# A change to a kernel

A Trainium2 kernel in Tile. Each change is traced through the code before it is run; then its result is given, and at the end why.

## The inputs

From the reference program:

~~~python
kernel_name = 'mk_seq_preln_d4_jaxref_r8_2510c3'
~~~

The reference program's inputs, by name, type and shape:

~~~text
L0_attn_hidden_states: float32 [8, 512, 128]
L0_attn_Wq: float32 [128, 128]
L0_attn_Wk: float32 [128, 128]
L0_attn_Wv: float32 [128, 128]
L0_attn_Wo: float32 [128, 128]
L0_ffn_Wv: float32 [128, 128]
L0_ffn_bv: float32 [128]
L0_ffn_Wg: float32 [8, 128]
L0_ffn_bg: float32 [8]
L0_ffn_Wp: float32 [8, 8, 128]
L0_ffn_alpha: float32 []
L0_ffn_g_r: float32 [8]
L0_ffn_b_r: float32 [8]
L0_ffn_g_c: float32 [8]
L0_ffn_b_c: float32 [8]
L0_ffn_W1: float32 [8, 32, 128]
L0_ffn_b1: float32 [8, 32]
L0_ffn_W2: float32 [8, 128, 32]
L0_ffn_b2: float32 [8, 128]
L1_attn_Wq: float32 [128, 128]
L1_attn_Wk: float32 [128, 128]
L1_attn_Wv: float32 [128, 128]
L1_attn_Wo: float32 [128, 128]
L1_attn_bo: float32 [128]
L1_attn_Wf: float32 [8, 64]
L1_attn_bf: float32 [64]
L1_ffn_router_w: float32 [16, 128]
L1_ffn_gate_up_proj: float32 [16, 128, 256]
L1_ffn_down_proj: float32 [16, 128, 128]
L1_ffn_shared_gate_w: float32 [512, 128]
L1_ffn_shared_up_w: float32 [512, 128]
L1_ffn_shared_down_w: float32 [128, 512]
L2_attn_WQ: float32 [128, 128]
L2_attn_WK: float32 [128, 128]
L2_attn_WV: float32 [128, 128]
L2_ffn_expert_sel: float32 [32, 128]
L2_ffn_keys: float32 [32, 128, 64]
L2_ffn_values: float32 [32, 64, 128]
L3_attn_norm1_w: float32 [128]
L3_attn_norm2_w: float32 [128]
L3_attn_dw_kernel: float32 [128, 1, 4]
L3_attn_dw_bias: float32 [128]
L3_attn_pw_w: float32 [128, 128]
L3_attn_pw_b: float32 [128]
L3_attn_x_proj_w: float32 [104, 8]
L3_attn_dt_proj_w: float32 [8, 8]
L3_attn_dt_proj_b: float32 [8]
L3_attn_A_log: float32 [16, 48]
L3_attn_out_proj_w: float32 [128, 128]
L3_attn_out_proj_b: float32 [128]
L3_attn_gate_w: float32 [256, 128]
L3_attn_up_w: float32 [256, 128]
L3_attn_down_w: float32 [128, 256]
L3_ffn_W_fc: float32 [512, 128]
L3_ffn_W_proj: float32 [128, 512]
~~~

## The kernel

This version passes the check below. Parts that the changes do not touch are left out, as marked.

~~~python
from contextlib import ExitStack
from fractions import Fraction
import concourse.bass as bass
import concourse.tile as tile
from concourse import mybir
from concourse._compat import with_exitstack
from concourse.masks import make_identity
F32 = mybir.dt.float32
BF16 = mybir.dt.bfloat16
AF = mybir.ActivationFunctionType
ALU = mybir.AluOpType
AX = mybir.AxisListType
PSUM = bass.MemoryType.PSUM
P = 128
NB = 8
S = 512
C = S // P
D = 128
T = NB * C
NH = 16
HD = 8
# ... lines 22 to 26 left out
def _spikes(steps=5, keep=0.9, level=1.0):
    keep, level = Fraction(str(keep)), Fraction(str(level))
    stretches = [(None, None, Fraction(0), Fraction(0), 0, 0)]
    for _ in range(steps):
        split = []
        for lo, hi, a, b, last, n in stretches:
            a, b = keep * a + 1, keep * b - last * level
            at = (level - b) / a
            if lo is None or at > lo:
                split.append((lo, at if hi is None else min(at, hi), a, b, 0, n))
            if hi is None or at < hi:
                split.append((at if lo is None else max(at, lo), hi, a, b, 1, n + 1))
        stretches = split
    stretches.sort(key=lambda s: (s[0] is not None, s[0] or 0))
# ... lines 41 to 46 left out
def eight_layers(ctx: ExitStack, tc: tile.TileContext, w: dict, out: bass.AP):
    nc = tc.nc
    const = ctx.enter_context(tc.tile_pool(name="const", bufs=1))
# ... lines 50 to 53 left out
    early = first_weights.enter_context(tc.tile_pool(name="early", bufs=1))
    ident = const.tile([P, P], F32, tag="ident", name="ident")
    make_identity(nc, ident)
# ... lines 57 to 62 left out
    def groups(name, n, size):
        t = const.tile([P, n], F32, tag=name, name=name)
        nc.gpsimd.memset(t, 1.0)
        nc.gpsimd.affine_select(
            out=t, in_=t, compare_op=ALU.is_ge, fill=0.0, base=0,
            pattern=[[-size, n]], channel_multiplier=1,
        )
        nc.gpsimd.affine_select(
            out=t, in_=t, compare_op=ALU.is_ge, fill=0.0, base=size - 1,
            pattern=[[size, n]], channel_multiplier=-1,
        )
        return t
    hm = groups("hm", NH, HD)
    pm = groups("pm", 2, 64)
    rev = const.tile([P, 32], F32, tag="rev", name="rev")
    nc.gpsimd.iota(
        rev, pattern=[[-1, 32]], base=32, channel_multiplier=0, allow_small_or_imprecise_dtypes=True
    )
    X = [xpool.tile([P, C, D], F32, tag=f"x{b}", name=f"x{b}") for b in range(NB)]
# ... lines 82 to 88 left out
    def load_later(name, shape, src):
        t = (early if name == "L1_ffn_router_w" else const).tile(shape, F32, tag=name, name=name)
        later.append((t, src))
# ... lines 92 to 99 left out
    a0 = {k: square(f"L0_attn_{k}") for k in ("Wq", "Wk", "Wv")}
# ... lines 101 to 116 left out
    f0_W2 = load("L0_ffn_W2", [P, 2, D], w["L0_ffn_W2"].rearrange("(k p) d -> p k d", p=P))
    f0_b2 = load("L0_ffn_b2", [P, D], w["L0_ffn_b2"])
    load_x(3)
    a1 = {k: square(f"L1_attn_{k}") for k in ("Wq", "Wk", "Wv", "Wo")}
    a1_bo = across("L1_attn_bo", D)
# ... lines 122 to 132 left out
    f1_sd = load_later(
        "L1_ffn_shared_down_w", [P, 4, D],
# ... lines 135 to 139 left out
    f2_v = load_later(
        "L2_ffn_values", [P, 16, D],
# ... lines 142 to 149 left out
    a3_ob = across("L3_attn_out_proj_b", D, load_later)
    a3_g = load_later("L3_attn_gate_w", [P, 256], w["L3_attn_gate_w"])
    a3_u = load_later("L3_attn_up_w", [P, 256], w["L3_attn_up_w"])
    a3_d = load_later(
        "L3_attn_down_w", [P, 2, D], w["L3_attn_down_w"].rearrange("(k p) d -> p k d", p=P)
# ... lines 155 to 158 left out
    a3_xc = load_later("L3_attn_x_proj_c", [P, 3, HD], w["L3_attn_x_proj_c"])
    a3_A = load_later("L3_attn_A_log", [P, 4, 3], w["L3_attn_A_log"])
    f3_fc = load_later("L3_ffn_W_fc", [P, 512], w["L3_ffn_W_fc"])
    f3_pr = load_later(
        "L3_ffn_W_proj", [P, 4, D], w["L3_ffn_W_proj"].rearrange("(k p) d -> p k d", p=P)
# ... lines 164 to 166 left out
    W = 192
    outside = const.tile([P, C], F32, tag="outside", name="outside")
    def banding(band):
        nc.gpsimd.memset(band, D**-0.5)
        for c in range(C):
            off = lo[c] - P * c
            nc.gpsimd.affine_select(
                out=band[:, c], in_=band[:, c], compare_op=ALU.is_ge, fill=0.0, base=32 + off,
                pattern=[[1, W]], channel_multiplier=-1,
            )
            nc.gpsimd.affine_select(
                out=band[:, c], in_=band[:, c], compare_op=ALU.is_ge, fill=0.0, base=31 - off,
                pattern=[[-1, W]], channel_multiplier=1,
# ... lines 180 to 182 left out
    def cols(c):
        return slice(c * P, (c + 1) * P)
    def stats(b, mv, x=None):
        x = X[b] if x is None else x
# ... lines 187 to 190 left out
    def inv_sqrt(src, eps, scale=1.0):
# ... lines 192 to 195 left out
        nc.vector.reciprocal(r, sd)
        return r
    def flipped(src, ps, dst, scale=None):
        for c in range(C):
            nc.tensor.transpose(ps[:, c, :], src[:, c, :], ident)
        flat = ps.rearrange("p c t -> p (c t)")
        if scale is None:
            nc.scalar.copy(dst, flat)
        else:
            nc.scalar.activation(dst, flat, AF.Copy, scale=scale)
    def l0_l1_ffn():
        E = 8
        E1 = 16
        NS = T + E1
        I32 = mybir.dt.int32
        U32 = mybir.dt.uint32
        ROOM = NB * S
        rows_in = dram.tile([E1 * ROOM + NS * P, D], F32, tag="f1_in", name="f1_in")
        rows_out = dram.tile([NS * P, D], F32, tag="f1_out", name="f1_out")
# ... lines 215 to 217 left out
        with ExitStack() as es:
            hold = es.enter_context(tc.tile_pool(name="h1", bufs=1))
            ps = es.enter_context(tc.tile_pool(name="a0p", bufs=2, space=PSUM))
# ... lines 221 to 225 left out
            nc.gpsimd.iota(
                free, pattern=[[ROOM, E1]], base=0, channel_multiplier=0,
# ... lines 228 to 231 left out
            before = hold.tile([P, P], F32, tag="before", name="before")
            nc.gpsimd.memset(before, 1.0)
            nc.gpsimd.affine_select(
                out=before, in_=before, compare_op=ALU.is_gt, fill=0.0, base=0,
                pattern=[[1, P]], channel_multiplier=-1,
# ... lines 237 to 239 left out
            def mm_tile():
                return ps.tile([P, S], F32, tag="mm", name="mm")
            def mm_four():
                return mm_tile().rearrange("p (c d) -> p c d", c=C)
            def two(name):
                return ps.tile([P, 2, S], F32, tag="two", name=name)
            def quad(q):
                return slice(32 * q, 32 * q + 32)
            def tiles(b):
                return slice(b * C, (b + 1) * C)
            def normal(b, mv, pool, tag="xn"):
                r = pool.tile([P, C], F32, tag="rstd", name="rstd", bufs=3)
                nc.gpsimd.tensor_scalar(r, mv[:, tiles(b), 1], 1e-5, None, ALU.add)
                nc.gpsimd.tensor_tensor(r, r, minus_half[:, 0:C], ALU.pow)
                yield True
                xn = pool.tile([P, C, D], F32, tag=tag, name=tag, bufs=3 if tag == "xn" else 2)
                for c in range(C):
                    nc.vector.scalar_tensor_tensor(
                        xn[:, c, :], X[b][:, c, :], mv[:, b * C + c, 0:1],
                        r[:, c : c + 1].to_broadcast([P, D]), ALU.subtract, ALU.mult,
# ... lines 260 to 262 left out
                flipped(xn, mm_four(), xT)
                yield xn, xT
            def shared(b):
# ... lines 266 to 270 left out
                for k in range(4):
                    gu = two("gu")
                    for i, m in enumerate((f1_sg, f1_su)):
                        nc.tensor.matmul(gu[:, i, :], m[:, cols(k)], xT, start=True, stop=True)
# ... lines 275 to 277 left out
                    if prev is not None:
# ... lines 279 to 283 left out
                nc.scalar.copy(oT, acc)
                yield True
                tr = mm_four()
                for c in range(C):
                    nc.tensor.transpose(tr[:, c, :], oT[:, cols(c)], ident)
                nc.vector.tensor_tensor(X[b], X[b], tr, ALU.add)
                yield True
            def step(gens):
                for g in list(gens):
                    if next(g, None) is None:
                        gens.remove(g)
# ... lines 295 to 298 left out
            experts2 = [in_turn([shared(b) for b in (NB - 3, NB - 2)])]
            with ExitStack() as es1:
                keep = es1.enter_context(tc.tile_pool(name="a0k", bufs=1))
                work = es1.enter_context(tc.tile_pool(name="a0", bufs=1))
                m4 = keep.tile([P, 4], F32, tag="m4", name="m4")
# ... lines 304 to 316 stand in the diff
                )
                row = keep.tile([P, 8], F32, tag="row", name="row")
                nc.vector.tensor_reduce(
                    row[:, 0:4], by_row.rearrange("p (m r) -> p r m", r=4)[:, :, 0:3], AX.X, ALU.add
                )
                to_all = keep.tile([P, 4, P], BF16, tag="to_all", name="to_all")
                nc.vector.tensor_copy(to_all, row[:, 0:4].unsqueeze(2).to_broadcast([P, 4, P]))
                nc.vector.tensor_reduce(
                    row, by_row.rearrange("p (m e) -> p e m", e=8)[:, :, 0:3], AX.X, ALU.add
                )
                identb = keep.tile([P, P], BF16, tag="identb", name="identb")
                nc.vector.tensor_copy(identb, ident)
                maxima = [keep.tile([P, C, 4, 32], BF16, tag=f"mx{i}", name=f"mx{i}") for i in range(2)]
                for m in maxima:
                    nc.gpsimd.memset(m, 0.0)
                sel = keep.tile([P, 4, 32], BF16, tag="sel", name="sel")
                for k in range(2):
                    nc.vector.tensor_copy(
# ... lines 335 to 341 stand in the diff
                def pieces(x, rest, at, shown=None):
                    for k in range(3):
                        p = at(k)
                        nc.vector.tensor_copy(p, x if shown is None else shown(x))
                        if k < 2:
                            if shown is not None:
# ... lines 348 to 350 left out
                def flipped_pieces(src, dst):
                    ps_b = ps.tile([P, C, P], BF16, tag="mm", name="mmb")
                    for c in range(C):
                        nc.tensor.transpose(ps_b[:, c, :], src[:, c, :], identb)
                    nc.scalar.copy(dst, ps_b.rearrange("p c t -> p (c t)"))
                sa = keep.tile([P, 1], F32, tag="sa", name="sa")
                nc.scalar.activation(sa, f0_al, AF.Sigmoid)
                gs = keep.tile([P, 2, E], F32, tag="gs", name="gs")
                nc.gpsimd.tensor_scalar(gs, f0_g, 1.0 / E, None, ALU.mult)
                wf = keep.tile([P, 4, 64], F32, tag="wf", name="wf")
                nc.vector.tensor_tensor(
                    wf, a1_Wf.unsqueeze(1).to_broadcast([P, 4, 64]),
                    m4.unsqueeze(2).to_broadcast([P, 4, 64]), ALU.mult,
                )
                bf3 = keep.tile([P, 3, 64], BF16, tag="bf3", name="bf3")
                left = keep.tile([P, P], F32, tag="left", name="left")
                pieces(a1_bf, left[:, 0:64], lambda k: bf3[:, k])
                own_bf = left[:, 0:64]
                nc.vector.tensor_scalar(own_bf, bf3[:, 0], by_row[:, 0:1], None, ALU.mult)
                for k in (1, 2):
                    nc.vector.scalar_tensor_tensor(
                        own_bf, bf3[:, k], by_row[:, k : k + 1], own_bf, ALU.mult, ALU.add
                    )
                bf4 = keep.tile([P, 4, 64], BF16, tag="bf4", name="bf4")
# ... lines 375 to 377 left out
                nc.vector.tensor_reduce(row[:, 0:1], by_row[:, 0:3], AX.X, ALU.add)
                nc.vector.tensor_copy(row3, row[:, 0:1].to_broadcast([P, P]))
                b2 = keep.tile([P, D], BF16, tag="b2", name="b2")
                nc.gpsimd.memset(b2, 0.0)
                b3 = keep.tile([P, 3, D], BF16, tag="b3", name="b3")
# ... lines 383 to 390 stand in the diff
                    for got in normal(b, mv0, work):
                        yield True
                    xT = got[1]
                    mm = mm_tile()
                    nc.tensor.matmul(mm, a0["Wq"], xT, start=True, stop=True)
                    qT = work.tile([P, S], F32, tag="qT", name="qT", bufs=2)
                    nc.scalar.activation(qT, mm, AF.Copy, scale=HD**-0.5)
                    mm = mm_tile()
                    nc.tensor.matmul(mm[:, 0:P], a0["Wk"], xT[:, 0:P], start=True, stop=True)
                    nc.tensor.matmul(mm[:, P : 2 * P], xT[:, 0:P], a0["Wv"], start=True, stop=True)
                    kb = work.tile([P, 4, P], F32, tag="kb", name="kb", bufs=2)
                    nc.vector.tensor_tensor(
# ... lines 403 to 415 stand in the diff
                    for c in range(C):
                        halves = [two("sc").rearrange("p i (r k) -> p (i r) k", k=P) for i in range(2)]
                        for q in range(4):
                            nc.tensor.matmul(
                                halves[q // 2][:, 4 * (q % 2) : 4 * (q % 2) + 4, :],
                                qT[quad(q), cols(c)], kb[quad(q)], start=True, stop=True,
                            )
                        for i in range(2):
                            sm = work.tile([P, 8, P], F32, tag="sm", name="sm", bufs=2)
                            nc.scalar.copy(sm, halves[i])
                            nc.gpsimd.affine_select(
                                out=sm, in_=sm, compare_op=ALU.is_ge, fill=-1e30, base=0,
                                pattern=[[0, 8], [-1, P]], channel_multiplier=1,
                            )
                            nc.vector.tensor_reduce(
                                mf[:, c, 2 * i : 2 * i + 2],
                                sm.rearrange("p (q r) k -> p q r k", q=2), AX.X, ALU.max, negate=True,
# ... lines 433 to 439 left out
                    ready[b] = qT, kb, vq, mxT
                    yield True
                sums_of = {}
                def exps(b, r):
                    qT, kb, vq, mxT = ready[b]
                    halves = [two("sT") for i in range(2)]
                    for k, (lhs, rhs) in enumerate(((kb, qT), (to_all, mxT))):
                        for q in range(4):
                            nc.tensor.matmul(
                                halves[q // 2][:, q % 2, :], lhs[quad(q), r, :], rhs[quad(q)],
                                start=(k == 0), stop=(k == 1),
# ... lines 451 to 457 stand in the diff
                            out=e4, in_=e4, compare_op=ALU.is_ge, fill=0.0, base=0,
                            pattern=[[0, 8], [1, P]], channel_multiplier=-1,
# ... lines 460 to 483 stand in the diff
                    nc.vector.tensor_tensor(X[b], X[b], pr, ALU.add)
                    stats(b, mv1)
                    gates.append(experts(b))
                    yield True
                def first_max(sc, last, E=E):
                    m = work.tile([P, C], F32, tag="oh_m", name="oh_m", bufs=2)
                    nc.vector.tensor_reduce(m, sc, AX.X, ALU.max)
                    eq = work.tile([P, C, E], F32, tag=f"oh_eq{E}", name="oh_eq", bufs=2)
                    nc.vector.tensor_tensor(eq, sc, m.unsqueeze(2).to_broadcast([P, C, E]), ALU.is_equal)
# ... lines 493 to 496 left out
                    nc.vector.tensor_reduce(f, eq, AX.X, ALU.max)
                    oh = work.tile([P, C, E], F32, tag=f"oh{E}", name="oh", bufs=4)
                    nc.vector.tensor_tensor(oh, eq, f.unsqueeze(2).to_broadcast([P, C, E]), ALU.is_equal)
# ... lines 500 to 502 left out
                def experts(b):
                    for got in normal(b, mv1, work):
                        yield True
                    xT = got[1]
                    mm = mm_tile()
# ... lines 508 to 511 left out
                    rp = mm_tile()[:, 0 : C * 72].rearrange("p (c f) -> p c f", c=C)
                    for c in range(C):
                        nc.tensor.matmul(rp[:, c, :], v[:, cols(c)], f0_Wgp, start=True, stop=True)
# ... lines 515 to 518 left out
                    sq = work.tile([P, C, 64], F32, tag="sq", name="sq")
                    nc.scalar.activation(sq, rp[:, :, 8:72], AF.Square)
                    yield True
                    nc.vector.tensor_reduce(
                        rc[:, 1], sq.rearrange("p c (e k) -> p c e k", e=E), AX.X, ALU.add
# ... lines 524 to 530 left out
                    nc.vector.tensor_reduce(m, v3, AX.X, ALU.add)
# ... lines 532 to 537 left out
                    nc.vector.tensor_reduce(rs, s2, AX.X, ALU.add)
# ... lines 539 to 552 left out
                    m2, oh2 = first_max(s, True)
                    w2 = work.tile([P, C], F32, tag="w2", name="w2", bufs=2)
                    nc.vector.tensor_tensor(w2, m2, m1, ALU.subtract)
# ... lines 556 to 560 left out
                    nc.vector.reciprocal(w1, w1)
# ... lines 562 to 574 left out
                    for k in range(2):
                        mm = mm_tile()
                        nc.tensor.matmul(mm, f0_W1[:, cols(k)], v, start=True, stop=True)
                        h = work.tile([P, S], F32, tag="h0", name="h0", bufs=2)
                        nc.scalar.activation(h, mm, AF.Silu, bias=f0_b1[:, k : k + 1])
                        hs.append(h)
                    yield True
                    sp = [mm_tile() for k in range(2)]
                    for k in range(2):
                        nc.tensor.matmul(
                            sp[k], sel[quad(k)].rearrange("p e i -> p (e i)"), wT[quad(k)],
# ... lines 586 to 590 left out
                    o = mm_tile()
# ... lines 592 to 596 left out
                    o = mm_four()
                    for c in range(C):
                        nc.tensor.transpose(o[:, c, :], v[:, cols(c)], ident)
                    nc.vector.tensor_tensor(X[b], X[b], o, ALU.add)
                    stats(b, mv2)
                    linear.append(features(b))
                    yield True
                def features(b):
                    for got in normal(b, mv2, work):
                        yield True
                    xT = got[1]
                    qk = []
                    for k in ("Wk", "Wq"):
                        mm = mm_tile()
                        nc.tensor.matmul(mm, a1[k], xT, start=True, stop=True)
                        t = work.tile([P, S], F32, tag=k, name=k)
                        nc.scalar.copy(t, mm)
                        qk.append(t)
                    kT, qT = qk
                    nc.gpsimd.tensor_tensor(X[b], X[b], a1_bo.unsqueeze(1).to_broadcast([P, C, D]), ALU.add)
                    yield True
# ... lines 618 to 625 stand in the diff
                        for k in range(2):
                            for q in range(4):
                                nc.tensor.matmul(
                                    halves[q // 2][:, q % 2, k, :], row3[quad(q)], bf4[quad(q)],
                                    start=True, stop=False,
                                )
                            for q in range(4):
                                nc.tensor.matmul(
                                    halves[q // 2][:, q % 2, k, :], kT[quad(q), cols(2 * cc + k)],
                                    wf[quad(q)].rearrange("p h f -> p (h f)"), start=False, stop=True,
                                )
                        here = kf[:, 2 * cc : 2 * cc + 2]
# ... lines 638 to 643 left out
                    qf = work.tile([P, 4, 2, S], F32, tag="qf", name="qf")
                    for i in range(2):
                        halves = [two("qq") for j in range(2)]
                        for q in range(4):
                            nc.tensor.matmul(
                                halves[q // 2][:, q % 2], wf[quad(q), 2 * i : 2 * i + 2, :], qT[quad(q)],
                                start=True, stop=True,
                            )
                        for j in range(2):
                            nc.scalar.activation(
# ... lines 654 to 692 stand in the diff
                    nc.vector.tensor_tensor(X[b], X[b], pr, ALU.add)
                    stats(b, mv3)
                    routers.append(router(b))
                    yield True
                def router(b):
                    for got in normal(b, mv3, work, "xr"):
                        yield True
                    xn, xT = got
                    nc.sync.dma_start(xT_d[b], xT)
                    lp = mm_four()[:, :, 0:E1]
                    for c in range(C):
                        nc.tensor.matmul(lp[:, c, :], xT[:, cols(c)], f1_rt, start=True, stop=True)
                    lg = work.tile([P, C, E1], F32, tag="lg", name="lg")
                    nc.scalar.copy(lg, lp)
                    yield True
                    m, oh = first_max(lg, True, E1)
                    nc.vector.tensor_copy(chosen[:, tiles(b)], oh)
# ... lines 710 to 714 left out
                    nc.vector.reciprocal(sg, sg)
                    nc.vector.tensor_tensor(xn, xn, sg.unsqueeze(2).to_broadcast([P, C, D]), ALU.mult)
                    both = mm_tile()[:, 0 : 2 * C * E1].rearrange("p (i c e) -> p i c e", i=2, c=C)
                    for i, m in enumerate((before, every)):
                        nc.tensor.matmul(
                            both[:, i], m, chosen[:, tiles(b)], start=True, stop=True
                        )
                    counts = work.tile([P, 2, C, E1], F32, tag="counts", name="counts")
                    nc.scalar.copy(counts, both)
                    both = counts
                    at = work.tile([P, C, E1], F32, tag="at", name="at")
                    for c in range(C):
                        nc.vector.tensor_tensor(at[:, c], both[:, 0, c], free, ALU.add)
                        nc.vector.tensor_tensor(free, free, both[:, 1, c], ALU.add)
                    yield True
                    nc.vector.tensor_tensor(at, at, chosen[:, tiles(b)], ALU.mult)
                    nc.vector.tensor_reduce(place[:, tiles(b)], at, AX.X, ALU.add)
                    nc.vector.tensor_copy(to[:, tiles(b)], place[:, tiles(b)])
# ... lines 733 to 743 left out
                early, tails, gates, linear, routers = [], [], [], [], []
                waiting = {}
                t = -LEAD
                while t < N * NB or waiting or early or tails or gates or linear or routers:
                    if (t + LEAD) % N == 0 and (t + LEAD) // N < NB:
                        early.append(scores((t + LEAD) // N))
                    if 0 < t <= 10:
# ... lines 751 to 757 stand in the diff
                        nc.sync.dma_start(*later.pop(0))
                    b, s = divmod(t, N)
                    r = s // 2
                    if s % 2 == 0:
                        if 0 <= b < NB:
# ... lines 763 to 774 stand in the diff
                    else:
                        step(early)
                        step(tails)
                        step(gates)
# ... lines 779 to 785 stand in the diff
                assert not later
            with ExitStack() as es1:
                work = es1.enter_context(tc.tile_pool(name="f1", bufs=2))
                keep = es1.enter_context(tc.tile_pool(name="f1k", bufs=1))
                slot = keep.tile([P, NS], F32, tag="slot", name="slot")
                nc.gpsimd.iota(
                    slot, pattern=[[P, NS]], base=0, channel_multiplier=0,
# ... lines 793 to 795 left out
                nc.gpsimd.iota(
                    first, pattern=[[ROOM, E1]], base=0, channel_multiplier=0,
# ... lines 798 to 815 left out
                nc.vector.tensor_reduce(who, ends, AX.X, ALU.add)
# ... lines 817 to 824 left out
                nc.vector.tensor_reduce(start, ends, AX.X, ALU.add)
# ... lines 826 to 833 left out
                def fetch(k):
                    xg = work.tile([P, 4, D], F32, tag="xg", name="xg", bufs=6)
# ... lines 836 to 841 left out
                    for i in range(4):
                        r = nc.s_assert_within(
                            of[i], 0, P * (E1 - 1),
                            skip_runtime_bounds_check_because="the expert's number is clamped",
# ... lines 846 to 848 left out
                        wt.append(t)
# ... lines 850 to 854 left out
                step(experts2)
# ... lines 856 to 862 left out
                by = keep.tile([P, T], F32, tag="by", name="by")
                nc.vector.tensor_reduce(by, moves, AX.X, ALU.add)
                nc.vector.tensor_tensor(place, place, by, ALU.add)
                nc.vector.tensor_copy(back_at, place)
                while experts1:
                    step(experts1)
                for _ in range(4):
                    step(experts2)
                def turned(k):
                    if k + AHEAD < NS // 4:
                        fetch(k + AHEAD)
                    xg, wt = slots.pop(k)
                    xgT = work.tile([P, 4, P], F32, tag="xgT", name="xgT")
                    flipped(xg, mm_four(), xgT.rearrange("p j t -> p (j t)"))
                    return xgT, wt
                ahead = turned(0)
                for k in range(NS // 4):
# ... lines 880 to 893 left out
                    step(experts2)
                    y = ps.tile([P, S], F32, tag=f"o{k % 2}", name="y", bufs=1)
                    for j in range(4):
                        nc.tensor.matmul(
                            y[:, cols(j)], act[:, j, :], wt[j][:, 2 * P :], start=True, stop=True
                        )
                    ys = work.tile([P, 4, D], F32, tag="ys", name="ys", bufs=3)
                    nc.vector.tensor_copy(ys, y.rearrange("p (j d) -> p j d", j=4))
                    nc.sync.dma_start(rows_out[here, :].rearrange("(j p) d -> p j d", p=P), ys)
    def l2_attn_l3_attn():
# ... lines 904 to 907 left out
        with ExitStack() as es:
            keep = es.enter_context(tc.tile_pool(name="a3k", bufs=1))
            work = es.enter_context(tc.tile_pool(name="a3", bufs=2))
            ps = es.enter_context(tc.tile_pool(name="a3m", bufs=2, space=PSUM))
# ... lines 912 to 914 left out
            def mm_tile():
                return ps.tile([P, S], F32, tag="mm", name="mm")
            def mm_four():
                return mm_tile().rearrange("p (c d) -> p c d", c=C)
            def tiles(b):
                return slice(b * C, (b + 1) * C)
            def rstd_of(mv, b, start=False):
                if start:
                    return inv_sqrt(mv[:, tiles(b), 1], eps5)
                r = work.tile([P, C], F32, tag="rstd", name="rstd", bufs=3)
                nc.vector.tensor_scalar(r, mv[:, tiles(b), 1], 1e-5, None, ALU.add)
                nc.gpsimd.tensor_tensor(r, r, minus_half[:, 0:C], ALU.pow)
                return r
            def normal(b, mv, r, xn, x=None, engine=nc.vector):
                x = X[b] if x is None else x
# ... lines 930 to 934 left out
            def step(gens):
                for g in list(gens):
                    if next(g, None) is None:
                        gens.remove(g)
# ... lines 939 to 941 left out
            wd = keep.tile([P, 2, NH, HD], F32, tag="wd", name="wd")
# ... lines 943 to 947 left out
            wk = keep.tile([P, 4, D], F32, tag="wk", name="wk")
            m4 = keep.tile([P, 4], F32, tag="m4", name="m4")
# ... lines 950 to 952 left out
            wc = keep.tile([P, G, 4, HD], F32, tag="wc", name="wc")
            sum_k = keep.tile([P, 2, 4, HD], F32, tag="sum_k", name="sum_k")
            def weights():
                for i, src in enumerate((a3_xp[:, 0:8], a3_dp)):
                    nc.gpsimd.tensor_tensor(
                        wd[:, i], src.unsqueeze(1).to_broadcast([P, NH, HD]),
                        hm.unsqueeze(2).to_broadcast([P, NH, HD]), ALU.mult,
# ... lines 960 to 962 left out
                mm = mm_tile()
                nc.tensor.transpose(mm[:, 0:P], w2[:, 0], ident)
                nc.scalar.copy(wdT, mm[:, 0:P])
                yield True
                mm = mm_tile()
# ... lines 968 to 970 left out
                mm = mm_tile()
                nc.tensor.matmul(mm[:, 0:P], wdT, w2[:, 1], start=True, stop=True)
                for dst, src in ((wdd, mm[:, 0:P]), (turn, ident)):
                    for i in range(2):
                        nc.scalar.copy(
# ... lines 976 to 984 left out
                nc.gpsimd.tensor_tensor(m4, hm[:, 0:4], hm[:, 4:8], ALU.add)
                nc.gpsimd.tensor_tensor(m4, m4, hm[:, 8:12], ALU.add)
                nc.gpsimd.tensor_tensor(m4, m4, hm[:, 12:16], ALU.add)
# ... lines 988 to 990 left out
                m16 = groups("m16", HD, 16)
                nc.gpsimd.tensor_tensor(n4, m16[:, 0:4], m16[:, 4:8], ALU.add)
                yield True
                for g in range(G):
                    for i in range(2):
                        nc.gpsimd.tensor_tensor(
                            wb[:, g, i],
                            a3_xp[:, 8 + 16 * g : 24 + 16 * g].unsqueeze(1).to_broadcast([P, 4, 16]),
                            m4.unsqueeze(2).to_broadcast([P, 4, 16]), ALU.mult,
# ... lines 1000 to 1003 left out
                    nc.gpsimd.tensor_tensor(
                        wc[:, g], a3_xc[:, g, :].unsqueeze(1).to_broadcast([P, 4, HD]),
                        n4.unsqueeze(2).to_broadcast([P, 4, HD]), ALU.mult,
# ... lines 1007 to 1009 left out
                for i in range(2):
                    nc.gpsimd.tensor_tensor(
                        sum_k[:, i, :, 4 * i : 4 * i + 4],
                        m4.unsqueeze(2).to_broadcast([P, 4, 4]),
# ... lines 1014 to 1021 left out
            def prepare(b, fine=False):
# ... lines 1023 to 1025 left out
                nc.gpsimd.tensor_tensor(rr, rr, mv3[:, tiles(b), 1], ALU.mult)
                nc.gpsimd.tensor_scalar(rr, rr, 1e-6, None, ALU.add)
                nc.gpsimd.tensor_tensor(rr, rr, minus_half[:, 0:C], ALU.pow)
                xn = work.tile([P, C, D], F32, tag="x1", name="x1", bufs=NB)
# ... lines 1030 to 1032 left out
                u = work.tile([P, C, D], F32, tag="u", name="u")
                nc.gpsimd.tensor_tensor(u, xn, rr.unsqueeze(2).to_broadcast([P, C, D]), ALU.mult)
                nc.gpsimd.tensor_tensor(xn, xn, a3_ob.unsqueeze(1).to_broadcast([P, C, D]), ALU.add)
# ... lines 1036 to 1038 left out
                flipped(u, mm_four(), up[:, 3:], scale=a3_n1)
                yield True
                mm = mm_tile()
# ... lines 1042 to 1048 left out
                mm = mm_tile()
                nc.tensor.matmul(mm, turn, xh, start=True, stop=True)
                xt = work.tile([P, S], F32, tag="xt", name="xt", bufs=1)
                nc.scalar.copy(xt, mm)
                mm = mm_tile()
# ... lines 1054 to 1083 left out
                dt_d, du_d = (
                    dram.tile([Q, HD, 4, S], F32, tag=k, name=k, bufs=3) for k in ("dt_d", "du_d")
# ... lines 1086 to 1118 left out
            with ExitStack() as es2:
                ffn = es2.enter_context(tc.tile_pool(name="f2", bufs=2))
# ... lines 1121 to 1236 left out
                def banded(b):
# ... lines 1238 to 1344 left out
                    rd = ffn.tile([P, C], F32, tag="rd", name="rd")
# ... lines 1346 to 1381 left out
                def add_up():
                    b, j, act, acc = sums.pop(0)
                    nc.tensor.matmul(acc, f2_v[:, j, :], act, start=(j == 0), stop=(j == J - 1))
                    if j == J - 1:
                        side.append(give_back(b, acc))
# ... lines 1387 to 1428 left out
            with ExitStack() as es2:
# ... lines 1430 to 1438 left out
                def give():
                    b, q, g, hs, xk = made.pop(0)
                    if g == 0:
                        zs[q] = ps3.tile([P, 2, S], F32, tag="Z", name="Z", bufs=1)
                    for j in range(4):
                        for i in range(2):
                            half = slice(64 * i, 64 * i + 64)
                            nc.tensor.matmul(
                                zs[q][32 * j : 32 * j + 32, i, :], wcf[half, g, :],
                                hs[j // 2][half, j % 2, :], start=(g == 0), stop=(g == G - 1),
                            )
                    if g < G - 1:
                        return
                    z = zs.pop(q)
                    zx = scan.tile([P, 2, S], F32, tag=f"zx{q}", name=f"zx{q}", bufs=1)
                    nc.vector.tensor_tensor(zx, z, xk.unsqueeze(1).to_broadcast([P, 2, S]), ALU.mult)
                    zs["x", q] = zx
                    if q == Q - 1:
                        side.append(project(b, [zs["x", k] for k in range(Q)]))
# ... lines 1458 to 1717 left out
~~~

## The check

Each version is built for the chip and then run in the instruction-level simulator with its race detector on. The run must end, and the outputs must be finite and agree with the reference within bounds. A version can fail by a data race, a semaphore race, a deadlock, NaN or inf, wrong values, a read of memory that it has not written, or a refusal by the build. The simulator fills memory that was never written with NaN and refuses most reads of bytes that still belong to an earlier tile. Tile gives a tile its slot at its first write; tiles of one tag take their slots in the order in which the code first writes them, while other ready work may be reordered; a deadlock over slots is found when the kernel is built. The race detector takes semaphore waits and drains, with what follows from them, as order. Queue order serves between TensorE's matmuls and transposes, except in the row-tile case below; on another engine it does not order a compute instruction's write after an earlier compute instruction's read, whatever the distance. It also counts as data races, when nothing orders them, two engines on one PSUM bank and 32-partition quadrant, reads included; two matmuls from different row tiles of one tiling mode into one bank and quadrant; and two Pool instructions in which different Q7 cores both read or both write the same 16 partitions, the cores being counted from each operand's start partition. A wait on an engine's compute instruction covers its earlier compute instructions. Most reads of SBUF or PSUM bytes last written under another tensor's name are refused, padding included.

## Change 1, to the kernel above

~~~diff
--- before.py
+++ after.py
@@ -304,13 +304,46 @@
                 nc.vector.tensor_tensor(m4, hm[:, 0:4], hm[:, 4:8], ALU.add)
                 nc.vector.tensor_tensor(m4, m4, hm[:, 8:12], ALU.add)
                 nc.vector.tensor_tensor(m4, m4, hm[:, 12:16], ALU.add)
-                own = keep.tile([P, 4, 4, HD], F32, tag="own", name="own")
-                nc.gpsimd.memset(own, 1.0)
-                nc.gpsimd.affine_select(
-                    out=own, in_=own, compare_op=ALU.is_equal, fill=0.0, base=0,
-                    pattern=[[1, 4], [-1, 4], [0, HD]], channel_multiplier=0,
+                m2 = keep.tile([P, 2], F32, tag="m2", name="m2")
+                nc.vector.tensor_reduce(
+                    m2, hm.rearrange("p (j e k) -> p e j k", e=2, k=2), AX.XY, ALU.add
                 )
-                own = own.rearrange("p r s d -> p r (s d)")
+                values = []
+                for n in range(3):
+                    vq = keep.tile([P, 4, 4, 2, 2, HD], F32, tag=f"vq{n}", name=f"vq{n}")
+                    nc.gpsimd.memset(vq, 0.0)
+                    for r in range(4):
+                        nc.gpsimd.memset(vq[:, :, r, r % 2, 1, :], 1.0)
+                    values.append(vq)
+                vo = keep.tile([P, C, 4, 2, 2, 2, HD], F32, tag="vo", name="vo")
+                nc.gpsimd.memset(vo, 1.0)
+                def divided(tiles, least):
+                    both = work.tile([P, 2, S], F32, tag="both", name="both", bufs=2)
+                    for i in range(2):
+                        nc.scalar.copy(both[:, i], tiles[i])
+                    yield True
+                    a = work.tile([P, C, D], F32, tag="toks", name="toks", bufs=2)
+                    for i in range(2):
+                        mm = mm_four()
+                        for c in range(C):
+                            nc.tensor.transpose(mm[:, c, :], both[:, i, cols(c)], ident)
+                        mm = mm.rearrange("p c (n k d) -> p (c n) k d", k=2, d=HD)
+                        rd = work.tile([P, 8 * C, 1], F32, tag="rd", name="rd", bufs=2)
+                        if least is None:
+                            nc.vector.reciprocal(rd, mm[:, :, 1, 0:1])
+                        else:
+                            nc.vector.tensor_scalar(rd, mm[:, :, 1, 0:1], least, None, ALU.max)
+                            nc.vector.reciprocal(rd, rd)
+                        nc.vector.tensor_tensor(
+                            a.rearrange("p c (q i h d) -> p (c q) i h d", q=4, i=2, h=2)[:, :, i],
+                            mm[:, :, 0].rearrange("p (n h) d -> p n h d", h=2),
+                            rd.rearrange("p (n h) o -> p n h o", h=2)
+                            .to_broadcast([P, 4 * C, 2, HD]), ALU.mult,
+                        )
+                    yield True
+                    aT = work.tile([P, S], F32, tag="aT", name="aT", bufs=2)
+                    flipped(a, mm_four(), aT)
+                    yield aT
                 by_row = keep.tile([P, 32], F32, tag="by_row", name="by_row")
                 nc.vector.tensor_reduce(
                     by_row, ident.rearrange("p (q j) -> p j q", q=4), AX.X, ALU.add
@@ -335,7 +368,8 @@
                         sel[quad(k)],
                         row[quad(k), 4 * k : 4 * k + 4].unsqueeze(2).to_broadcast([32, 4, 32]),
                     )
-                zeros = keep.tile([P, C, 4, 32], F32, tag="zeros", name="zeros")
+                zeros = work.tile([P, C, 4, 256], F32, tag="kf", name="zeros")
+                zeros = zeros.rearrange("p c q f -> p (c q f)")[:, 0:S]
                 nc.gpsimd.memset(zeros, 0.0)
                 we = keep.tile([P, C, 4, 32], BF16, tag="we", name="we")
                 nc.gpsimd.memset(we, 0.0)
@@ -383,8 +417,6 @@
                 pieces(f0_b2, left, lambda k: b3[:, k])
                 for k in range(3):
                     nc.vector.tensor_copy(b2[quad(k)], b3[quad(k), k])
-                one = keep.tile([P, 32], F32, tag="one", name="one")
-                nc.vector.memset(one, 1.0)
                 ready = {}
                 def scores(b):
                     stats(b, mv0)
@@ -403,13 +435,11 @@
                         kb, mm[:, 0:P].unsqueeze(1).to_broadcast([P, 4, P]),
                         m4.unsqueeze(2).to_broadcast([P, 4, P]), ALU.mult,
                     )
-                    vq = work.tile([P, 4, 4, 32], F32, tag="vq", name="vq", bufs=3)
-                    nc.vector.tensor_tensor(
-                        vq,
-                        mm[:, P : 2 * P].rearrange("p (q f) -> p q f", q=4).unsqueeze(2)
-                        .to_broadcast([P, 4, 4, 32]),
-                        own.unsqueeze(1).to_broadcast([P, 4, 4, 32]), ALU.mult,
-                    )
+                    vq = values[b % 3]
+                    v4 = mm[:, P : 2 * P].rearrange("p (q r d) -> p q r d", q=4, r=4)
+                    for r in range(4):
+                        nc.vector.tensor_copy(vq[:, :, r, r % 2, 0, :], v4[:, :, r, :])
+                    vq = vq.rearrange("p q r h k d -> p q r (h k d)")
                     yield True
                     mx = maxima[b % 2]
                     mf = work.tile([P, C, 4, 4], F32, tag="mf", name="mf", bufs=2)
@@ -451,7 +481,7 @@
                             )
                     eT = []
                     for i in range(2):
-                        e = work.tile([P, 2, S], F32, tag="eT", name="eT", bufs=4)
+                        e = work.tile([P, 2, S], F32, tag="eT", name="eT", bufs=2)
                         nc.scalar.activation(e, halves[i], AF.Exp)
                         e4 = e.rearrange("p q (c t) -> p (q c) t", c=C)
                         nc.gpsimd.affine_select(
@@ -460,24 +490,22 @@
                         )
                         eT.append(e)
                     return eT
-                def add_up(b, r, i, eT):
-                    if r == 0:
+                def add_up(b, r, eT):
+                    i = r // 2
+                    if r % 2 == 0:
                         sums_of[b, i] = ps.tile([P, S], F32, tag=f"o{i}", name=f"o{i}", bufs=1)
                     o = sums_of[b, i]
                     vq = ready[b][2]
                     for q in range(4):
                         nc.tensor.matmul(
-                            o[quad(q)], vq[:, q, r, :] if i == 0 else own[:, r, :],
-                            eT[q // 2][:, q % 2, :], start=(r == 0), stop=(r == 3),
+                            o[quad(q)], vq[:, q, r, :], eT[q // 2][:, q % 2, :],
+                            start=(r % 2 == 0), stop=(r % 2 == 1),
                         )
                 def give(b):
                     ready.pop(b)
-                    rd = work.tile([P, S], F32, tag="rd", name="rd", bufs=2)
-                    nc.vector.reciprocal(rd, sums_of.pop((b, 1)))
-                    aT = work.tile([P, S], F32, tag="aT", name="aT", bufs=2)
-                    nc.vector.tensor_tensor(aT, rd, sums_of.pop((b, 0)), ALU.mult)
-                    yield True
-                    yield True
+                    for got in divided([sums_of.pop((b, i)) for i in range(2)], None):
+                        yield True
+                    aT = got
                     pr = mm_four()
                     for k in range(C):
                         nc.tensor.matmul(pr[:, k, :], aT[:, cols(k)], a0["Wo"], start=True, stop=True)
@@ -618,8 +646,10 @@
                     mm = mm_tile()
                     for c in range(C):
                         nc.tensor.matmul(mm[:, cols(c)], xT[:, cols(c)], a1["Wv"], start=True, stop=True)
-                    v = work.tile([P, C, D], F32, tag="v1", name="v1")
-                    nc.scalar.copy(v, mm.rearrange("p (c d) -> p c d", c=C))
+                    nc.scalar.copy(
+                        vo.rearrange("p c q i h k d -> p (c q i h) k d")[:, :, 0],
+                        mm.rearrange("p (n d) -> p n d", d=HD),
+                    )
                     kf = work.tile([P, C, 4, 256], F32, tag="kf", name="kf")
                     for cc in range(C // 2):
                         halves = [two("kq").rearrange("p i (k f) -> p i k f", k=2) for i in range(2)]
@@ -654,39 +684,37 @@
                                 qf[:, 2 * j : 2 * j + 2, i, :], halves[j], AF.Relu, bias=a1_bf2
                             )
                         yield True
-                    kv = mm_tile().rearrange("p (k r f) -> p k r f", k=2, r=4)
-                    for k in range(2):
+                    kv = mm_tile()[:, 0 : 2 * P].rearrange("p (i h f) -> p i h f", i=2, h=2)
+                    for i in range(2):
                         for c in range(C):
                             for q in range(4):
                                 nc.tensor.matmul(
-                                    kv[quad(q), k], v[:, c, quad(q)] if k == 0 else one,
-                                    kf[:, c, q, :], start=(c == 0), stop=(c == C - 1),
+                                    kv[quad(q), i], vo[:, c, q, i].rearrange("p h k d -> p (h k d)"),
+                                    kf[:, c, q, P * i : P * i + P], start=(c == 0), stop=(c == C - 1),
                                 )
-                    km = work.tile([P, 2, 4, 64], F32, tag="km", name="km")
+                    km = work.tile([P, 2, 2, 64], F32, tag="km", name="km")
                     nc.vector.tensor_tensor(
-                        km, kv, m4.unsqueeze(1).unsqueeze(3).to_broadcast([P, 2, 4, 64]), ALU.mult
-                    )
-                    yield True
-                    kt = work.tile([P, S], F32, tag="kt", name="kt")
-                    flipped(km.rearrange("p k (i h) f -> p (k i) (h f)", i=2), mm_four(), kt)
-                    kt = kt.rearrange("p (k m) -> p k m", k=4)
+                        km, kv, m2.unsqueeze(1).unsqueeze(3).to_broadcast([P, 2, 2, 64]), ALU.mult
+                    )
+                    yield True
+                    kt = work.tile([P, 2, P], F32, tag="kt", name="kt")
+                    mm = mm_tile()
+                    for i in range(2):
+                        nc.tensor.transpose(
+                            mm[:, cols(i)], km[:, i].rearrange("p h f -> p (h f)"), ident
+                        )
+                    nc.scalar.copy(kt.rearrange("p i m -> p (i m)"), mm[:, 0 : 2 * P])
                     yield True
                     o = two("o")
-                    for k in (1, 0):
-                        for i in range(2):
-                            for q in range(4):
-                                nc.tensor.matmul(
-                                    o[quad(q), k, :], kt[:, 2 * k + i, quad(q)], qf[:, q, i, :],
-                                    start=(i == 0), stop=(i == 1),
-                                )
-                    rd = work.tile([P, S], F32, tag="rd", name="rd", bufs=2)
-                    nc.vector.tensor_scalar(rd, o[:, 1, :], 1e-6, None, ALU.max)
-                    aT = work.tile([P, S], F32, tag="aT", name="aT", bufs=2)
-                    nc.scalar.copy(aT, o[:, 0, :])
-                    nc.vector.reciprocal(rd, rd)
-                    nc.gpsimd.tensor_tensor(aT, rd, aT, ALU.mult)
-                    yield True
-                    yield True
+                    for i in range(2):
+                        for q in range(4):
+                            nc.tensor.matmul(
+                                o[quad(q), i, :], kt[:, i, quad(q)], qf[:, q, i, :],
+                                start=True, stop=True,
+                            )
+                    for got in divided((o[:, 0], o[:, 1]), 1e-6):
+                        yield True
+                    aT = got
                     pr = mm_four()
                     for c in range(C):
                         nc.tensor.matmul(pr[:, c, :], aT[:, cols(c)], a1["Wo"], start=True, stop=True)
@@ -751,7 +779,7 @@
                         per = (E1 * ROOM + NS * P) // 10
                         nc.sync.dma_start(
                             rows_in[per * (t - 1) : per * t, :].rearrange("(p n j) d -> p n (j d)", p=P, j=4),
-                            zeros.rearrange("p c k e -> p (c k e)").unsqueeze(1)
+                            zeros.unsqueeze(1)
                             .to_broadcast([P, per // (4 * P), 4 * D]),
                         )
                     elif t > 0 and later:
@@ -763,12 +791,6 @@
                             waiting[b, r] = exps(b, r)
                         step(tails)
                         step(gates)
-                        old = (b, r - 1) if r else (b - 1, 3)
-                        if old in waiting:
-                            add_up(*old, 0, waiting.pop(old))
-                            if old[1] == 3:
-                                tails.append(give(old[0]))
-                                step(tails)
                         step(routers)
                         step(linear)
                         step(early)
@@ -779,7 +801,10 @@
                         step(routers)
                         step(linear)
                         if (b, r) in waiting:
-                            add_up(b, r, 1, waiting[b, r])
+                            add_up(b, r, waiting.pop((b, r)))
+                            if r == 3:
+                                tails.append(give(b))
+                                step(tails)
                     if t > N * NB + 1 and t % 3:
                         step(experts1)
                     t += 1
~~~

### Trace

1. The hunks in order.
- Setup: `own` goes. `m2` [P,2], `values` (three `vq0..2`), `vo` and the generator `divided` (tags `both`, `toks`, `rd`, `aT`, PSUM tag `mm`) arrive.
- `zeros` moves to `work` tag `kf`; `one` goes.
- `scores`: `vq = values[b % 3]`, four vector copies.
- `exps`: `eT` bufs 4 to 2.
- `add_up`: one group per pair of `r`, tags `o0`/`o1`. `give` uses `divided`.
- `features`: `v1` becomes `vo`; `kv`, `km`, `kt` change shape, and `o` its matmuls; the tail uses `divided`.
- Main loop: zero DMA source; `add_up` runs once per odd step, then `give`.

2. `m2`. `hm` is 1 where p//8 equals the head. The view `(j e k) -> p e j k` gives head 4j+2e+k, and the XY reduction leaves [P,2]. So `m2[p,e]` is 1 where (p%32)//16 == e. Partition 5 gives e=0, partition 20 gives e=1. All of `hm` is written before. The operand is SBUF fp32, legal on VectorE.

3. Who writes all of `vq`? `memset(vq, 0.0)` covers 4·4·2·2·8 = 512 elements, then 1.0 goes to `[:, :, r, r % 2, 1, :]`. The copy per r writes `[:, :, r, r % 2, 0, :]`, [P,4,8], from `v4[:, :, r, :]`, [P,4,8]. The flattened last 32 are (h k d). For r=0: values at 0..7, ones at 8..15, zeros at 16..31. For r=3: h=1, values at 16..23, ones at 24..31. The zeros and ones are never overwritten.

4. Can `values[b % 3]` be rewritten while batch b is still needed? Its last read is traced at t=8b+7. The next writer is `scores(b+3)`, started at 8b+24-LEAD. LEAD is in a left-out line. `kb` and `qT` have only two buffers with last reads at 8b+6, and `scores(b+2)` writes them at the same stage, eight trips before `scores(b+3)`. The printed rotation is therefore at least as roomy for `vq` as for `kb`. The real WAR is a tracked access on the tile, so TensorE's reads are waited for.

5. `add_up`. Trip r=0: tile `o0`, four matmuls into quadrants 0..3, start=True. r=1: stop. r=2 opens `o1`, r=3 closes it. Each start clears only its bank and quadrant, and the other pair has another bank. Within a quadrant r=0 fills rows h=0 and adds zero to h=1; r=1 does the reverse. Rows 16h+8k+d therefore hold numerator (k=0) and sum (k=1) for head 4q+2i+h. All 128 partitions are written.

6. `eT` with two buffers. Even t: `exps(b,r)` writes two tiles. Odd t: `add_up(b, r, waiting.pop((b, r)))` traces their last reads. At the next even t both slots have their readers already traced. For the last, b=7 r=3, t=62 writes and t=63 reads, then `give(7)` starts. `waiting` is empty after that, so the while condition can end. No slot cycle appears.

7. `ready.pop(b)` now runs at t=8b+7 after all four `exps` and `add_up` calls. `divided` copies both PSUM tiles in that same `step(tails)`, so `o0` is released before `add_up(b+1,0)` at 8b+9 asks for it.

8. `divided`, by shapes. Transposes put [token, c, 128] in `mm`; the view is [P,32,2,8], n = 2q+h inside each c. `rd` [P,32,1] reads `mm[:, :, 1, 0:1]`, [P,32,1]. The product output is [P,16,2,8] at offset 16i in `a`, index (c q), h, d; inputs are [P,16,2,8] from PSUM and the broadcast `rd`. The only PSUM tensor input is `mm`, within the Trainium skill's PSUM page limit of one for VectorE. Feature 32q+16i+8h+d is head 4q+2i+h, the order `Wo` had. i=0 and i=1 together fill `a` before `flipped` reads it. Zero sums in layer 0? The row maximum still enters the exponent unchanged, so none arises from this edit.

9. What does the caller receive? The yields are True, True, aT, so the last `got` is aT. `give` forwards True each time, so `step` does not drop it. `both`, `toks` and `aT` each live across one boundary. `give` and `features` are each started every 8 trips and take three yields here, so two buffers suffice for two streams. Whether a left-out line also uses tag `toks` cannot be seen.

10. `zeros` under tag `kf`, one buffer. Is its last read traced before the next `kf` tile? Reads are at t=1..10. `give(0)` yields at t=7, 8 and 9 and ends at about 10; `experts(0)` then takes many trips before `features(0)` exists. So `kf` is first written well after t=10 and merely waits for the DMAs. Extents: rows 16·4096+48·128 = 71680, per = 7168, 7168/512 = 14; source [P,14,512] from 512 memset columns. No unwritten column is read.

11. `vo`. The memset writes all 1024 elements to 1.0. The ScalarE copy writes [P,64,8] at k=0 from n = (c q i h), matching v's columns. Could `features(b+1)` overwrite it early? `kf` also has one buffer, is written after `vo` and read by the same matmuls; generators are eight trips apart, and the printed yields between write and read number two, with a few left-out lines beside them. The shared tile's WAR is tracked.

12. `kv`. 256 columns of one bank. Output [32,2,64] takes rhs `kf[..., P*i : P*i+P]`, 128 columns, heads 2i and 2i+1. Does start for i=1 harm i=0? It clears bits, not data, as the skill's PSUM page states, and i=0 has already stopped at c=3. `km` keeps h'=h through `m2`: rows (p%32)//16. The view [P,1,2,1] broadcasts to [P,2,2,64].

13. `kt` and `o`. Two transposes fill `mm[:, 0:256]`, and exactly those are copied. `kt[:, i, quad(q)]` has partitions (h f), as does `qf[:, q, i, :]` built from `wf[quad(q), 2i:2i+2]`. i=0 and i=1 go to separate banks of `two`. Rows k=1 carry the ones sum. The 1e-6 floor precedes the reciprocal as before. The copies of both banks are traced in the same trip as the matmuls.

14. Names. `m2` in `experts` is local there; `features` sees the outer one. Printed uses of `own`, `one` and `zeros` are all converted.

15. Space per partition. Added: `vo` 4 KiB, `both` 8, `toks` 4. Removed: `eT` 8, `rd` nearly 4, `v1` 2, `zeros` 2, `km` and `kt` 1 each, `own` 0.5. `values` equals the old three `vq`. The net falls. PSUM tags are unchanged, eight banks.

16. Nothing found leads to a fault. The riskiest access is `zeros` sharing the `kf` slot, closed by `if 0 < t <= 10:` against the late start of `features(0)`. Next is the persistent `values[b % 3]`, closed by tracked WAR and the rotation. The forecast is a pass, with the left-out lines as the remaining doubt.

Verdict before the run: it passes the check (chance of passing: 86 in 100).

### Result

The version passed the check. It also gave the right result on a Trainium2 chip.

## Why change 1 passed

A near version deadlocked:

~~~text
DeadlockException: Deadlock detected!
Tile mmb_2314 (needed by I-2315, InstMatmult from kernel.py::388) is waiting for a slot of tag 'mm' of pool 'a0p' (bufs=2); all of that tag's slots are held by mm_2297, mm_2305.
Tile toks_2296 (needed by I-2304, InstTensorTensor from kernel.py::337) is waiting for a slot of tag 'toks' (without tag= or offset=, a tile's tag is its name) of pool 'a0' (bufs=1); all of that tag's slots are held by toks_2245.
If the tiles on a line above must be live at the same time, raise bufs= for their tag or give some of them another tag.
  line 1740, in kernel: with tile.TileContext(nc) as tc:
~~~

From that version to this one:

~~~diff
--- before.py
+++ after.py
@@ -323,5 +323,5 @@
                         nc.scalar.copy(both[:, i], tiles[i])
                     yield True
-                    a = work.tile([P, C, D], F32, tag="toks", name="toks")
+                    a = work.tile([P, C, D], F32, tag="toks", name="toks", bufs=2)
                     for i in range(2):
                         mm = mm_four()
@@ -398,6 +398,5 @@
                 )
                 bf3 = keep.tile([P, 3, 64], BF16, tag="bf3", name="bf3")
-                left = work.tile([P, C, 64], F32, tag="sq", name="left")
-                left = left.rearrange("p c f -> p (c f)")[:, 0:P]
+                left = keep.tile([P, P], F32, tag="left", name="left")
                 pieces(a1_bf, left[:, 0:64], lambda k: bf3[:, k])
                 own_bf = left[:, 0:64]
@@ -483,5 +482,5 @@
                     eT = []
                     for i in range(2):
-                        e = work.tile([P, 2, S], F32, tag="eT", name="eT", bufs=4)
+                        e = work.tile([P, 2, S], F32, tag="eT", name="eT", bufs=2)
                         nc.scalar.activation(e, halves[i], AF.Exp)
                         e4 = e.rearrange("p q (c t) -> p (q c) t", c=C)
~~~

The place that could most easily break is `a` in `divided`. It is written before a `yield True` and read by `flipped(a, mm_four(), aT)` only after it. `give` and `features` both run `divided`, stepped from `tails` and `linear`, so one stream can write its `a` while the other's still awaits its transposes. `name="toks", bufs=2` keeps this right: each stream holds one such tile across one boundary, and each generator starts once per eight trips.

The near version had `toks` without `bufs=2`. Its message shows `toks_2296`, needed by the multiply I-2304, waiting for `toks_2245`. Both `mm` slots are held by `mm_2297` and `mm_2305`, likely the two transposed tiles of that same `divided`, which only its multiplies free. `mmb_2314` waits for an `mm` slot. The transposes that would free `toks_2245` need an `mm` tile too, and likely stand later in code order, behind `mmb_2314`. That closes the cycle. Which generator owned `toks_2245` is not named.

The rule comes from the check's text and the message: slots of one tag are given in the code's write order, so a held tile must not need, for its release, a slot queued behind the tile that waits for it. With two slots I-2304 can proceed and free `mm`.

The trace in hindsight. The forecast was right. Step 9 decided it: `both`, `toks` and `aT` "each live across one boundary", two streams, two buffers. It did not follow the chain through the two `mm` slots that the message shows. Step 16 put the greatest risk on `zeros` in the `kf` slot, whereas the near failure lay in `toks`. Steps 4 (LEAD), 9 (other users of `toks`) and 11 (yields near `vo`) rested partly on left-out lines. The pass settles that those lines create no slot cycle or race in the check; the chip run separately gave the right result.

To carry over. When a helper generator shared by two interleaved streams keeps a tile across a yield, count the streams against that tag's `bufs`. Also follow which PSUM slots stay held while the tile's writer waits.
